# A change to a kernel

A Trainium2 kernel in raw Bass. Each change is traced through the code before it is run; then its result is given, and at the end why.

## The inputs

From the reference program:

~~~python
kernel_name = 'mk_adj_ffn_d1_adj_256_5d840a'
~~~

The reference program's inputs, by name, type and shape:

~~~text
x: float32 [4096, 256]
adj: int32 [4096, 4096]
L0_gnn_W: float32 [4, 256, 64]
L0_gnn_a: float32 [4, 128, 1]
L0_ffn_ln1_w: float32 [256]
L0_ffn_ln2_w: float32 [256]
L0_ffn_wq: float32 [256, 256]
L0_ffn_wk: float32 [128, 256]
L0_ffn_wv: float32 [128, 256]
L0_ffn_wo: float32 [256, 256]
L0_ffn_router_w: float32 [8, 256]
L0_ffn_w1: float32 [8, 682, 256]
L0_ffn_w2: float32 [8, 256, 682]
L0_ffn_w3: float32 [8, 682, 256]
~~~

## The kernel

This version passes the check below. Parts that the changes do not touch are left out, as marked.

~~~python
from contextlib import ExitStack
import numpy as np
import concourse.bass as bass
from concourse import mybir
P = 128
N = 4096
C = 256
KC = C // P
NT = N // P
CH = 512
NC = N // CH
TPC = CH // P
H = 4
D = C // H
DA = D + 1
PARTS = 3
GW = PARTS * DA
KV = 2
VW = 2 * (D + 1)
QKW = 6 * P
E = 8
HID = 682
MF = HID // P
# ... lines 24 to 37 stand in the diff
ACT = mybir.ActivationFunctionType
AX = mybir.AxisListType
F32 = mybir.dt.float32
BF16 = mybir.dt.bfloat16
U32 = mybir.dt.uint32
F32R = mybir.dt.float32r
class Pool:
    def __init__(self, nc, ctx):
        self.nc, self.ctx, self.sems = nc, ctx, []
    def sb(self, name, shape, dt=F32):
        return self.ctx.enter_context(self.nc.sbuf_tensor(name, shape, dt))
    def bank(self, name, dt=F32, banks=1):
        cols = banks * (512 if dt == F32 else 1024)
        return self.ctx.enter_context(self.nc.psum_tensor(name, [P, cols], dt))
    def sem(self, name):
        if not self.sems:
            self.ctx.callback(self.clear)
        self.sems.append(self.nc.alloc_semaphore(name=name))
        return self.sems[-1]
# ... lines 57 to 59 left out
class Chain:
    def __init__(self, eng, sem):
        self.eng, self.sem, self.n = eng, sem, 0
    def step(self, ins):
        self.n += 1
        ins.then_inc(self.sem, 1)
        self.eng.wait_ge(self.sem, self.n)
def spread(ap, axis, count):
    ap = ap.unsqueeze(axis)
    shape = list(ap.shape)
    shape[axis] = count
    return ap.to_broadcast(shape)
def inverse_root(chain, v, root, y, t, roots_out, n):
    chain.eng.wait_ge(roots_out, n)
# ... lines 74 to 78 left out
def graph_prepare(nc, io, keep):
    with ExitStack() as ctx:
# ... lines 81 to 85 left out
        ident = m.sb("gp_ident", [P, P])
# ... lines 87 to 95 left out
        wh = m.sb("gp_wh", [P, NT, H, DA])
        rows = m.sb("gp_rows", [H, N])
# ... lines 98 to 139 left out
        stored = m.sem("gp_stored")
        block = ctx.enter_context(nc.Block())
        LOADS = 5
        def run(eng, pair):
            with eng.Fori(0, NT // 2 - 1) as i:
                pair(i, False)
            pair(NT // 2 - 1, True)
# ... lines 147 to 159 left out
        def _(pe):
            pe.wait_ge(loaded, 16 * LOADS)
            for k in range(KC):
                for h in range(H):
                    for s in range(2):
                        col = k * 2 * H + (1 - s) * H + h
# ... lines 166 to 169 left out
            def turn(b, done, kept):
                pe.wait_ge(xn_done, done)
                if kept is not None:
                    pe.wait_ge(xt_kept, kept)
                for k in range(KC):
                    last = pe.transpose(ps_t[b][:, k * P:(k + 1) * P], xn[:, b, k * P:(k + 1) * P], ident[:])
                last.then_inc(xn_turned, 1)
            def pair(i, last_pair):
# ... lines 178 to 199 left out
        def _(act):
# ... lines 201 to 204 left out
            def pair(i, last):
# ... lines 206 to 252 left out
        def _(dve):
# ... lines 254 to 267 left out
            def pair(i, last):
# ... lines 269 to 299 left out
def layer_norm_tail(chain, st, mu, var, tmp, var_done, raw_var=None):
# ... lines 301 to 314 left out
    STEPS = H * NP2
# ... lines 316 to 336 left out
        rows_in = [m.sem(f"ga_rows_in{h}") for h in range(H)]
        x_in = m.sem("ga_x_in")
        turned = m.sem("ga_turned")
# ... lines 340 to 346 left out
        stored = m.sem("ga_stored")
# ... lines 348 to 385 left out
                def turn(n):
                    q, k, b = n // (NP2 // 4), n % (NP2 // 4), n % AHEAD
                    if k == 0:
                        pe.wait_ge(adj_in[q], c * 16 + 16)
                    if n >= AHEAD:
                        pe.wait_ge(no_edge_kept[n % 2], c * (NP2 // 2) + (n - AHEAD) // 2 + 1)
                    for j in range(2):
                        for it in range(TPC):
                            last = pe.transpose(ps_t[b][:, j * CH + it * P:j * CH + (it + 1) * P],
                                                nat[:, q, it, (2 * k + j) * P:(2 * k + j + 1) * P], identb[:])
                    last.then_inc(turned, 1)
# ... lines 397 to 514 left out
def products(pe, out, lhs, rhs, start=True, stop=True, shared=False):
    n = len(lhs)
    for k in range(n):
        (lh, ll), (rh, rl) = lhs[k], rhs[k]
        pe.matmul(out, lh, rh, start=start and k == 0, stop=False, skip_group_check=shared)
        pe.matmul(out, lh, rl, start=False, stop=False, skip_group_check=shared)
        last = pe.matmul(out, ll, rh, start=False, stop=stop and k == n - 1, skip_group_check=shared)
    return last
def project_qkv(nc, io, keep):
    with ExitStack() as ctx:
# ... lines 525 to 527 left out
        raw = m.sb("pq_raw", [P, KC, QKW + P])
        wh = m.sb("pq_wh", [P, KC, QKW + P], F32R)
        wl = m.sb("pq_wl", [P, KC, QKW + P], F32R)
        ln1 = m.sb("pq_ln1", [P, KC])
        ident = m.sb("pq_ident", [P, P])
# ... lines 533 to 564 left out
        turned = m.sem("pq_turned")
# ... lines 566 to 578 left out
        stored = m.sem("pq_stored")
# ... lines 580 to 582 left out
        def run(eng, chunk):
            with eng.Fori(0, NC // 2 - 1) as pair:
                for b in range(2):
                    chunk(pair * 2 + b, b, pair, False)
            for b in range(2):
                chunk(NC - 2 + b, b, NC // 2 - 1, b == 1)
        @block.sync
        def _(sp):
            def load_trig(c, b):
                sp.dma_start(trig[b][:], io["trig"][:, :, bass.ds(c * CH, CH)]).then_inc(trig_in[b], 16)
            def chunk(c, b, pair, last):
# ... lines 594 to 597 left out
                at = bass.ds(c * CH, CH)
# ... lines 599 to 627 left out
        def _(act):
            def high_part(c, b):
                act.wait_ge(turned, c + 1)
                for k in range(KC):
                    act.activation(hh[b][:, k, :], ps_t[k][:], ACT.Copy, scale=ln1[:, k:k + 1]).then_inc(hh_done, 1)
# ... lines 633 to 652 left out
        def _(pe):
            def turn(c):
                pe.wait_ge(hn_done, c * TPC + TPC)
                for k in range(KC):
                    for it in range(TPC):
                        last = pe.transpose(ps_t[k][:, it * P:(it + 1) * P], hn[:, it, k * P:(k + 1) * P], ident[:])
                last.then_inc(turned, 1)
            def chunk(c, b, pair, last_chunk):
# ... lines 661 to 663 left out
                for j in range(3):
# ... lines 665 to 668 left out
                    for s, ps in ((0, ps_a), (1, ps_b)):
                        col = slice((2 * j + s) * P, (2 * j + s + 1) * P)
# ... lines 671 to 674 left out
                for it in range(TPC):
                    tok = slice(it * P, (it + 1) * P)
# ... lines 677 to 685 left out
        def _(dve):
# ... lines 687 to 691 left out
            def low_part(c, b):
                for k in range(KC):
                    dve.wait_ge(hh_done, c * KC + (k + 1))
                    dve.scalar_tensor_tensor(hl[b][:, k, :], ps_t[k][:], ln1[:, k:k + 1], hh[b][:, k, :].bitcast(F32), ALU.mult,
                                             ALU.subtract).then_inc(hl_done, 1)
            def chunk(c, b, pair, last):
                if not last:
                    dve.wait_ge(turned, c + 1)
                    normalise(c + 1)
                dve.wait_ge(trig_in[b], pair * 16 + 16)
                dve.wait_ge(moved[b], pair * (16 * MOVES))
                for j in range(3):
# ... lines 704 to 711 left out
                    dve.tensor_tensor(ta[:, j, :], ta[:, j, :], tb[:, j, :], ALU.add).then_inc(rope_done, 1)
                    dve.wait_ge(rope_done, c * 3 + (j + 1))
                    dve.wait_ge(rh_done, c * 3 + (j + 1))
                    dve.tensor_tensor(rl[b][:, j, :], ta[:, j, :], rh[b][:, j, :].bitcast(F32), ALU.subtract).then_inc(rl_done, 1)
                dve.wait_ge(vh_done, c + 1)
                vt = va[:, bass.ds(c * TPC, TPC), :, :].rearrange("p t g d -> p (t g) d")
                dve.tensor_tensor(vt[:, :, DA:DA + D], ps_v[:].rearrange("p (t g d) -> p (t g) d", g=KV, d=D),
                                  vt[:, :, 0:D].bitcast(F32), ALU.subtract).then_inc(vl_done, 1)
            dve.wait_ge(loaded, 16 * LOADS)
            dve.wait_ge(wh_done, 1)
            dve.tensor_tensor(wl[:], raw[:], wh[:].bitcast(F32), ALU.subtract).then_inc(wl_done, 1)
# ... lines 723 to 731 left out
            dve.tensor_scalar(mean_square[:], mean_square[:], 1e-6, None, ALU.add).then_inc(ms_done, 1)
            with dve.Fori(0, NT // 4) as i:
                for b in range(4):
                    t = i * 4 + b
                    dve.tensor_scalar(y[:, bass.ds(t, 1), :], y[:, bass.ds(t, 1), :], mu[:, bass.ds(t, 1)], rstd[:, bass.ds(t, 1)],
                                      ALU.subtract, ALU.mult).then_inc(y_done, 1)
# ... lines 738 to 740 left out
            low_part(0, 0)
            run(dve, chunk)
def sequence_attention(nc, io, keep):
    with ExitStack() as ctx:
        m = Pool(nc, ctx)
        identb = m.sb("sa_identb", [P, P], BF16)
        ident = m.sb("sa_ident", [P, P])
        late_k = m.sb("sa_late_k", [P, P], BF16)
# ... lines 749 to 755 stand in the diff
        qa = [m.sb(f"sa_qa{b}", [P, CH], F32R) for b in range(3)]
        qb = [m.sb(f"sa_qb{b}", [DA, CH], F32R) for b in range(3)]
        mx = [m.sb(f"sa_mx{b}", [P, TPC, NC]) for b in range(2)]
        m4 = [m.sb(f"sa_m4{b}", [P, TPC]) for b in range(2)]
        dg = m.sb("sa_dg", [P, TPC, P], F32R)
        ph = [m.sb(f"sa_ph{b}", [P, CH], F32R) for b in range(3)]
        pl = [m.sb(f"sa_pl{b}", [P, CH], F32R) for b in range(3)]
# ... lines 763 to 765 left out
        ps_n = [m.bank(f"sa_ps_n{b}") for b in range(2)]
# ... lines 767 to 769 left out
        ps_x = m.bank("sa_ps_x")
# ... lines 771 to 786 left out
        ph_done = m.sem("sa_ph_done")
        pl_done = m.sem("sa_pl_done")
# ... lines 789 to 793 left out
        stored = [m.sem(f"sa_stored{b}") for b in range(2)]
        block = ctx.enter_context(nc.Block())
        ROUNDS = [(c, b) for c in range(NC) for b in range(2)]
        R = len(ROUNDS)
        first = [[(it, kc, CH if kc < c else (it + 1) * P) for it in range(TPC) for kc in range(c + 1)] for c, _ in ROUNDS]
        second = [[(kt, max(0, kt - c * TPC) * P) for kt in range((c + 1) * TPC)] for c, _ in ROUNDS]
        first_before = [sum(map(len, first[:n])) for n in range(R + 1)]
        second_before = [sum(map(len, second[:n])) for n in range(R + 1)]
        FIRST, SECOND = first_before[R], second_before[R]
        assert FIRST % 2 == 0
        EARLY, MARGIN, BOOST = 5, 1, 2
        def ahead(n, i):
            within, all_ = spread_at(n) - MARGIN + 1 if len(second[n]) > 4 else 1, len(first[n + 1])
            def until(i):
                return 0 if i == 0 else min(all_, BOOST + i * (all_ - BOOST) // within)
# ... lines 809 to 816 stand in the diff
            sp.wait_ge(zeros_set, 1)
            with sp.Fori(0, KV) as g:
                for n, (c, b) in enumerate(ROUNDS):
                    sp.wait_ge(y_done, g * R + (n + 1))
# ... lines 821 to 827 stand in the diff
            sp.wait_ge(blanked, 16 * KV * len(BLANKED_AT))
        @block.gpsimd
        def _(pool):
            pool.memset(onesf[:], 1.0).then_inc(ones_set, 1)
            for tile, name in ((identb, "ident"), (late_k, "late_k"), (late_q, "late_q")):
                pool.dma_start(tile[:], io[name]).then_inc(cast_in, 16)
            with pool.Fori(0, KV) as g:
                rows = bass.ds(g * D, D)
                pool.wait_ge(p_used, g * SECOND)
                def load_kv(tiles, done):
                    at = slice(tiles.start * P, tiles.stop * P)
                    pool.dma_start(ks[0:D, at], io["k_high"][rows, at]).then_inc(done, 16)
                    pool.dma_start(ks[D:P, at], io["k_low"][rows, at]).then_inc(done, 16)
                    pool.dma_start(kb[0:D, at], io["k_high"][rows, at]).then_inc(done, 16)
                    pool.dma_start(va[:, tiles], io["va"][bass.ds(g, 1), :, tiles, :].rearrange("g p t d -> (g p) t d")).then_inc(done, 16)
                load_kv(slice(0, TPC), kv_first_in)
                for n, (c, b) in enumerate(ROUNDS):
                    if n >= 3:
                        pool.wait_ge(p_used, g * SECOND + second_before[n - 2])
                    head, at = bass.ds(g * (2 * D) + b * D, D), slice(c * CH, (c + 1) * CH)
                    pool.dma_start(qa[n % 3][0:D, :], io["q_high"][head, at]).then_inc(q_in[n % 3], 16)
                    pool.dma_start(qa[n % 3][D:P, :], io["q_high"][head, at]).then_inc(q_in[n % 3], 16)
                    pool.dma_start(qb[n % 3][0:D, :], io["q_low"][head, at]).then_inc(q_in[n % 3], 16)
# ... lines 851 to 853 left out
        def _(pe):
# ... lines 855 to 857 left out
            with pe.Fori(0, KV) as g:
                def first_pass(n, some):
# ... lines 860 to 863 left out
                    for i in some:
                        it, kc, cols = first[n][i]
                        step = first_before[n] + i
                        pe.wait_ge(part_max[step % 2], g * (FIRST // 2) + step // 2)
                        ps = ps_n[step % 2]
# ... lines 869 to 879 left out
                def scores(n, i):
                    c, _ = ROUNDS[n]
                    kt, lo = second[n][i]
                    step = second_before[n] + i
                    pe.wait_ge(pl_done, g * SECOND + max(0, step - 2))
                    ps, keys = ps_s[step % 3], slice(kt * P, (kt + 1) * P)
# ... lines 886 to 890 left out
                def weigh(n, i):
                    kt, lo = second[n][i]
# ... lines 893 to 933 left out
        def _(act):
# ... lines 935 to 940 left out
            with act.Fori(0, KV) as g:
# ... lines 942 to 949 left out
                def exps(n, i):
                    lo, step = second[n][i][1], second_before[n] + i
                    act.wait_ge(full_scored, g * SECOND + (step + 1))
                    act.activation(ps_s[step % 3][:, lo:CH], ps_s[step % 3][:, lo:CH], ACT.Exp, scale=D ** -0.5).then_inc(exp_done, 1)
                def high_part(n, i):
                    lo, step = second[n][i][1], second_before[n] + i
                    act.wait_ge(exp_done, g * SECOND + (step + 1))
                    act.wait_ge(p_used, g * SECOND + max(0, step - 2))
                    act.activation(ph[step % 3][:, lo:CH], ps_s[step % 3][:, lo:CH], ACT.Copy).then_inc(ph_done, 1)
# ... lines 959 to 969 left out
        def _(dve):
            dve.memset(zeros[:], 0.0).then_inc(zeros_set, 1)
            dve.wait_ge(const_in, 16)
            with dve.Fori(0, KV) as g:
                def maxima(n, some):
                    for i in some:
                        it, kc, cols = first[n][i]
# ... lines 977 to 988 left out
                def finish(n):
# ... lines 990 to 994 left out
                    dve.tensor_tensor(yo[n % 2][:], px[:, :, 0:D], spread(rec[:], 2, D), ALU.mult).then_inc(y_done, 1)
                maxima(0, range(len(first[0])))
                shift(0)
                for n in range(R):
                    for i, (kt, lo) in enumerate(second[n]):
                        step = second_before[n] + i
                        dve.wait_ge(ph_done, g * SECOND + (step + 1))
                        dve.tensor_tensor(pl[step % 3][:, lo:CH], ps_s[step % 3][:, lo:CH], ph[step % 3][:, lo:CH].bitcast(F32),
                                          ALU.subtract).then_inc(pl_done, 1)
# ... lines 1004 to 1010 left out
def join_and_route(nc, io, keep):
    with ExitStack() as ctx:
        m = Pool(nc, ctx)
        y = keep.y
        ident = m.sb("jr_ident", [P, P])
# ... lines 1016 to 1021 left out
        ln2 = m.sb("jr_ln2", [P, KC])
        plan = m.sb("jr_plan", [P, PLAN_COLS])
        before = m.sb("jr_before", [P, P], BF16)
# ... lines 1025 to 1039 left out
        first = m.sb("jr_first", [P, NT, E])
        second = m.sb("jr_second", [P, NT, E])
        pick = m.sb("jr_pick", [P, NT, E])
        chosen = m.sb("jr_chosen", [P, NT, E], BF16)
        top = m.sb("jr_top", [P, NT])
        within = m.sb("jr_within", [P, NT, E])
# ... lines 1046 to 1052 stand in the diff
        ended = m.sb("jr_ended", [P, SLOTS, E])
        owner = m.sb("jr_owner", [P, SLOTS])
        ps_t = [[m.bank(f"jr_ps_t{b}{k}") for k in range(KC)] for b in range(2)]
        ps_y = [m.bank(f"jr_ps_y{b}") for b in range(2)]
        ps_l = m.bank("jr_ps_l")
        ps_g = m.bank("jr_ps_g")
# ... lines 1059 to 1066 left out
        expert_in = [m.sem(f"jr_expert_in{b}") for b in range(2)]
# ... lines 1068 to 1096 left out
        def _(sp):
            sp.dma_start(wo[:], io["w_o"].rearrange("(k p) o -> p k o", p=P)).then_inc(loaded, 16)
            sp.dma_start(ident[:], io["ident"]).then_inc(loaded, 16)
            sp.dma_start(wr[:], io["w_r"].rearrange("(k p) o -> p k o", p=P)).then_inc(loaded, 16)
            sp.dma_start(ln2[:], io["ln2"]).then_inc(loaded, 16)
            sp.dma_start(plan[:], io["plan"]).then_inc(loaded, 16)
# ... lines 1103 to 1134 left out
        def _(pe):
# ... lines 1136 to 1138 left out
            with pe.Fori(0, NC // 2) as i:
# ... lines 1140 to 1146 left out
                for b in range(2):
                    pe.wait_ge(ah_done, i * 2 + (b + 1))
                    pe.wait_ge(al_done, i * 2 + (b + 1))
                    for half in range(2):
                        pe.wait_ge(y2_done, i * 4 + max(0, 2 * b + half - 1))
                        for j in range(2):
                            tok = slice((2 * half + j) * P, (2 * half + j + 1) * P)
# ... lines 1154 to 1231 left out
        def _(dve):
# ... lines 1233 to 1236 left out
            with dve.Fori(0, NC // 2) as i:
# ... lines 1238 to 1242 left out
                for q in range(4):
                    dve.wait_ge(joined, i * 4 + (q + 1))
                    yt = y[:, bass.ds(i * 8 + 2 * q, 2), :]
                    dve.tensor_tensor(yt, yt, ps_y[q % 2][:].rearrange("p (t f) -> p t f", t=2), ALU.add).then_inc(y2_done, 1)
            dve.wait_ge(sq_done, NT // 2)
            dve.tensor_scalar(var[:], sq[:], 1.0 / C, 1e-6, ALU.mult, ALU.add).then_inc(ms_done, 1)
            inverse_root(chain, var[:], root[:], r2[:], tmp[:], root_done, 1)
            def normalise(c):
                tiles = slice(c * TPC, (c + 1) * TPC)
                dve.tensor_tensor(hn[:, tiles, :], y[:, tiles, :], spread(r2[:, tiles], 2, C), ALU.mult).then_inc(hn_done, 1)
            def keep_scores(c):
                dve.wait_ge(lt_turned, c + 1)
                dve.tensor_copy(lg[:, c * TPC:(c + 1) * TPC, :], ps_g[:, 0:TPC * E].rearrange("p (t e) -> p t e", e=E)).then_inc(lg_kept, 1)
# ... lines 1256 to 1270 left out
            dve.tensor_tensor(lg[:], lg[:], spread(one[:], 2, E), ALU.subtract).then_inc(shifted, 1)
# ... lines 1272 to 1283 left out
            chain.step(dve.scalar_tensor_tensor(w8[:], first[:], -2.0, w8[:], ALU.mult, ALU.add))
            choose(second)
            chain.step(dve.tensor_tensor(pick[:], second[:], first[:], ALU.add))
# ... lines 1287 to 1289 left out
            chain.step(dve.tensor_copy(of_tile[:].rearrange("p t e -> p (t e)"), ps_g[:, 0:NT * E]))
            old = of_tile
            for n in range(NT.bit_length() - 1):
                new, far = upto[n % 2], 1 << n
                chain.step(dve.tensor_copy(new[:, 0:far, :], old[:, 0:far, :]))
# ... lines 1295 to 1301 stand in the diff
            chain.step(dve.tensor_tensor(ended[:], spread(end[:], 1, SLOTS), spread(plan[:, SLOT], 2, E), ALU.is_le))
            chain.step(dve.tensor_reduce(owner[:], ended[:], AX.X, ALU.add))
# ... lines 1304 to 1310 stand in the diff
                chain.step(dve.tensor_tensor(pick[:], old[:], mine[:], ALU.mult))
                chain.step(dve.tensor_reduce(place[:], pick[:], AX.X, ALU.add))
                dve.tensor_copy(keep.place[:, r, :], place[:]).then_inc(places_done, 1)
                dve.wait_ge(places_done, r + 1)
            chain.step(dve.tensor_reduce(one[:], w8[:], AX.X, ALU.add))
            chain.step(dve.tensor_scalar(one[:], one[:], 1e-9, None, ALU.add))
            chain.step(dve.reciprocal(one[:], one[:]))
            for r, mine in enumerate((first, second)):
                chain.step(dve.tensor_tensor(pick[:], lg[:], mine[:], ALU.mult))
                chain.step(dve.tensor_reduce(top[:], pick[:], AX.X, ALU.add))
                chain.step(dve.tensor_tensor(keep.share[:, r, :], top[:], one[:], ALU.mult))
            dve.wait_ge(expert_high, 1)
            dve.tensor_tensor(keep.wl[0][:], keep.raw[0][:], keep.wh[0][:].bitcast(F32), ALU.subtract).then_inc(expert_low, 1)
def gather_expert(pool, io, keep, slot):
# ... lines 1325 to 1349 stand in the diff
        xl_done = m.sem("ex_xl_done")
        expert_in = [m.sem(f"ex_expert_in{b}") for b in range(2)]
        high_split = m.sem("ex_high_split")
        low_split = m.sem("ex_low_split")
        up_done = m.sem("ex_up_done")
        silu_done = m.sem("ex_silu_done")
# ... lines 1356 to 1523 stand in the diff
        m = Pool(nc, ctx)
        y = keep.y
        got = [[m.sb(f"cb_got{b}{r}", [P, C]) for r in range(2)] for b in range(RING)]
        row_in = [[m.sem(f"cb_row_in{b}{r}") for r in range(2)] for b in range(RING)]
        half = m.sem("cb_half")
        added = m.sem("cb_added")
        stored = m.sem("cb_stored")
        block = ctx.enter_context(nc.Block())
        @block.gpsimd
        def _(pool):
            for t in range(NT):
                if t >= RING:
                    pool.wait_ge(added, t - RING + 1)
                for r in range(2):
                    pool.indirect_dma_start(got[t % RING][r][:], None, io["expert_rows"],
                                            bass.IndirectOffsetOnAxis(keep.place[:, r, t:t + 1], 0)).then_inc(row_in[t % RING][r], 16)
        @block.vector
        def _(dve):
            for t in range(NT):
                for r, done in enumerate((half, added)):
                    dve.wait_ge(row_in[t % RING][r], 16 * (t // RING + 1))
                    if r == 1:
                        dve.wait_ge(half, t + 1)
                    dve.scalar_tensor_tensor(y[:, t, :], got[t % RING][r][:], keep.share[:, r, t:t + 1], y[:, t, :],
                                             ALU.mult, ALU.add).then_inc(done, 1)
        @block.sync
        def _(sp):
            for c in range(NC):
                sp.wait_ge(added, (c + 1) * TPC)
                to = io["out"][c * CH:(c + 1) * CH, :].rearrange("(t p) f -> p t f", p=P)
                sp.dma_start(to, y[:, c * TPC:(c + 1) * TPC, :]).then_inc(stored, 16)
            sp.wait_ge(stored, 16 * NC)
class Keep:
    pass
# ... lines 1558 to 1564 stand in the diff
    scratch(nc, io)
    keep = Keep()
    with ExitStack() as ctx:
        g = Pool(nc, ctx)
        keep.s1 = g.sb("s1", [P, NT, H])
        keep.s2 = g.sb("s2", [P, NT, H])
        keep.e1 = g.sb("e1", [P, NT, H])
        keep.f1 = g.sb("f1", [P, NT, H])
        keep.mean = g.sb("mean_wh", [P, C])
        keep.ge = g.sb("ge", [P, NT * H, GW], BF16)
        keep.gf = g.sb("gf", [P, NT * H, GW], BF16)
        graph_prepare(nc, io, keep)
        graph_attention(nc, io, keep)
    keep = Keep()
    with ExitStack() as ctx:
        g = Pool(nc, ctx)
        keep.y = g.sb("y", [P, NT, C])
        project_qkv(nc, io, keep)
        sequence_attention(nc, io, keep)
        keep.place = g.sb("place", [P, 2, NT], U32)
        keep.share = g.sb("share", [P, 2, NT])
        keep.owner_row = g.sb("owner_row", [P, SLOTS], U32)
        keep.raw = [g.sb(f"expert_raw{b}", [P, EW]) for b in range(2)]
        keep.wh = [g.sb("expert_high0", [P, EW], F32R)]
        keep.wl = [g.sb("expert_low0", [P, EW], F32R)]
# ... lines 1590 to 1594 left out
def lay_out(inputs):
    def given(name):
        return np.asarray(inputs[name])
    def turned(w):
# ... lines 1599 to 1606 left out
    up = np.zeros((E, C, UPW), w1.dtype)
    for t in range(MF):
        rows = slice(t * P, (t + 1) * P)
# ... lines 1610 to 1613 left out
    down = np.zeros((E, MT * P, C), w2.dtype)
    down[:, :HID] = w2.transpose(0, 2, 1)
    w_experts = np.zeros((E, P, EW), w1.dtype)
    for k in range(KC):
        w_experts[:, :, k * UPW:(k + 1) * UPW] = up[:, k * P:(k + 1) * P]
    w_experts[:, :, KC * UPW:KC * UPW + MT * C] = down.reshape(E, MT, P, C).transpose(0, 2, 1, 3).reshape(E, P, MT * C)
    inv_freq = 1.0 / 10000.0 ** (np.arange(0, D, 2, dtype=np.float32) / D)
    freqs = np.outer(np.arange(N, dtype=np.float32), inv_freq)
    emb = np.concatenate([freqs, freqs], axis=-1)
    cos, sin = np.cos(emb).T, np.sin(emb).T
    sin = np.concatenate([-sin[:D // 2], sin[D // 2:]])
    trig = np.stack([np.tile(cos, (P // D, 1)), np.tile(sin, (P // D, 1))], axis=1).astype(np.float32)
# ... lines 1626 to 1632 stand in the diff
    arrays = {
        "x": given("x"),
        "adj": given("adj"),
        "w_cat": w.transpose(1, 0, 2).reshape(C, C),
        "w_t": w.transpose(0, 2, 1),
        "a_t": a.reshape(H, 2, D).transpose(2, 0, 1).reshape(D, 2 * H),
        "w_qkv": np.concatenate(pieces, axis=1),
        "ln1": given("L0_ffn_ln1_w").reshape(KC, P).T,
        "ln2": given("L0_ffn_ln2_w").reshape(KC, P).T,
# ... lines 1642 to 1658 left out
    io = {name: nc.dram_tensor(name, a.shape, mybir.dt.from_np(a.dtype), kind="ExternalInput").ap() for name, a in arrays.items()}
# ... lines 1660 to 1662 left out
~~~

## The check

Each version is built for the chip and then run in the instruction-level simulator with its race detector on. The run must end, and the outputs must be finite and agree with the reference within bounds. A version can fail by a data race, a semaphore race, a deadlock, NaN or inf, wrong values, a read of memory that it has not written, or a refusal by the build. The simulator fills memory that was never written with NaN and refuses most reads of bytes that still belong to an earlier tile. The race detector takes semaphore waits and drains, with what follows from them, as order. Queue order serves between TensorE's matmuls and transposes, except in the row-tile case below; on another engine it does not order a compute instruction's write after an earlier compute instruction's read, whatever the distance. It also counts as data races, when nothing orders them, two engines on one PSUM bank and 32-partition quadrant, reads included; two matmuls from different row tiles of one tiling mode into one bank and quadrant; and two Pool instructions in which different Q7 cores both read or both write the same 16 partitions, the cores being counted from each operand's start partition. A wait on an engine's compute instruction covers its earlier compute instructions. Most reads of SBUF or PSUM bytes last written under another tensor's name are refused, padding included.

## Change 1, to the kernel above

~~~diff
--- before.py
+++ after.py
@@ -24,14 +24,15 @@
 MR = HID - MF * P
 UPW = MF * 2 * P + 64 + MR
 MT = MF + 1
-PIECES = MT - 1
-EW = (KC * UPW + MT * C + PIECES - 1) // PIECES * PIECES
-SLOTS = 2 * N // CH + E - 1
+EW = KC * UPW + MT * C
+TOK = 256
+NS = N // TOK
+SLOTS = 2 * N // TOK + E - 1
 RANK = slice(0, E)
-EDGES = slice(E, E + NC)
-UPTO = slice(E + NC, E + NC + E * E)
-SLOT = slice(E + NC + E * E, E + NC + E * E + SLOTS)
-ROW = slice(E + NC + E * E + SLOTS, E + NC + E * E + SLOTS + 1)
+EDGES = slice(E, E + NS)
+UPTO = slice(E + NS, E + NS + E * E)
+SLOT = slice(E + NS + E * E, E + NS + E * E + SLOTS)
+ROW = slice(E + NS + E * E + SLOTS, E + NS + E * E + SLOTS + 1)
 PLAN_COLS = ROW.stop
 SLOPE = 0.2
 ALU = mybir.AluOpType
@@ -749,7 +750,7 @@
         late_q = m.sb("sa_late_q", [P, P], BF16)
         onesf = m.sb("sa_onesf", [P, P])
         ones = m.sb("sa_ones", [P, DA], F32R)
-        zeros = m.sb("sa_zeros", [P, SLOTS * CH * C // (P * 4)])
+        zeros = m.sb("sa_zeros", [P, SLOTS * TOK * C // (P * 6)])
         ks = m.sb("sa_ks", [P, N], F32R)
         kb = m.sb("sa_kb", [DA, N], F32R)
         va = m.sb("sa_va", [P, NT, VW], F32R)
@@ -809,8 +810,8 @@
             return range(until(i), until(i + 1))
         def spread_at(n):
             return len(second[n]) - (EARLY if len(second[n]) > 4 else 3)
-        BLANKED_AT = (7, 11)
-        BLANK = SLOTS * CH // KV // len(BLANKED_AT)
+        BLANKED_AT = (7, 9, 11)
+        BLANK = SLOTS * TOK // KV // len(BLANKED_AT)
         @block.sync
         def _(sp):
             sp.dma_start(ident[:], io["ident"]).then_inc(const_in, 16)
@@ -821,7 +822,7 @@
                     sp.dma_start(io["ya"][c * CH:(c + 1) * CH, bass.ds(g * (2 * D) + b * D, D)].rearrange("(t p) d -> p t d", p=P),
                                  yo[n % 2][:]).then_inc(stored[n % 2], 16)
                     if n in BLANKED_AT:
-                        at = g * (SLOTS * CH // KV) + BLANKED_AT.index(n) * BLANK
+                        at = g * (SLOTS * TOK // KV) + BLANKED_AT.index(n) * BLANK
                         sp.dma_start(io["sorted_rows"][bass.ds(at, BLANK), :].rearrange("(p r) f -> p (r f)", p=P), zeros[:]).then_inc(blanked, 16)
             for b in range(2):
                 sp.wait_ge(stored[b], 8 * KV * R)
@@ -1046,7 +1047,7 @@
         of_tile = m.sb("jr_of_tile", [P, NT, E])
         upto = [m.sb(f"jr_upto{b}", [P, NT, E]) for b in range(2)]
         place = m.sb("jr_place", [P, NT])
-        over = m.sb("jr_over", [P, E, NC])
+        over = m.sb("jr_over", [P, E, NS])
         slots = m.sb("jr_slots", [P, E])
         sums = m.sb("jr_sums", [P, E, E])
         end = m.sb("jr_end", [P, E])
@@ -1295,7 +1296,7 @@
                 chain.step(dve.tensor_tensor(new[:, far:, :], old[:, far:, :], old[:, 0:NT - far, :], ALU.add))
                 old = new
             count = old[:, NT - 1, :]
-            chain.step(dve.tensor_tensor(over[:], spread(count, 2, NC), spread(plan[:, EDGES], 1, E), ALU.is_gt))
+            chain.step(dve.tensor_tensor(over[:], spread(count, 2, NS), spread(plan[:, EDGES], 1, E), ALU.is_gt))
             chain.step(dve.tensor_reduce(slots[:], over[:], AX.X, ALU.add))
             chain.step(dve.tensor_tensor(sums[:], spread(slots[:], 1, E), plan[:, UPTO].rearrange("p (a b) -> p a b", b=E), ALU.mult))
             chain.step(dve.tensor_reduce(end[:], sums[:], AX.X, ALU.add))
@@ -1304,7 +1305,7 @@
             chain.step(dve.tensor_scalar(owner[:], owner[:], E - 1.0, float(P), ALU.min, ALU.mult))
             dve.tensor_tensor(keep.owner_row[:], owner[:], plan[:, ROW].to_broadcast([P, SLOTS]), ALU.add).then_inc(owners_done, 1)
             chain.step(dve.tensor_tensor(end[:], end[:], slots[:], ALU.subtract))
-            chain.step(dve.scalar_tensor_tensor(old[:], spread(end[:], 1, NT), float(CH), old[:], ALU.mult, ALU.add))
+            chain.step(dve.scalar_tensor_tensor(old[:], spread(end[:], 1, NT), float(TOK), old[:], ALU.mult, ALU.add))
             chain.step(dve.tensor_tensor(old[:], old[:], of_tile[:], ALU.subtract))
             chain.step(dve.tensor_tensor(old[:].rearrange("p t e -> p (t e)"), old[:].rearrange("p t e -> p (t e)"), ps_l[:, 0:NT * E], ALU.add))
             for r, mine in enumerate((first, second)):
@@ -1325,25 +1326,28 @@
     return pool.indirect_dma_start(keep.raw[slot % 2][:], None, io["w_experts"],
                                    bass.IndirectOffsetOnAxis(keep.owner_row[:, slot:slot + 1], 0))
 def experts(nc, io, keep):
-    PIECE = EW // PIECES
-    TURN_AT = MT - 3
+    TT = TOK // P
+    UNITS = MT // 2
+    STEPS = SLOTS * UNITS
+    PER_SLOT = 2 * UNITS
     with ExitStack() as ctx:
         m = Pool(nc, ctx)
         ident = m.sb("ex_ident", [P, P])
         ln2 = m.sb("ex_ln2", [P, KC])
-        rows = [m.sb(f"ex_rows{b}", [P, TPC, C]) for b in range(2)]
-        xh = [m.sb(f"ex_xh{b}", [P, KC, CH], F32R) for b in range(2)]
-        xl = [m.sb(f"ex_xl{b}", [P, KC, CH], F32R) for b in range(2)]
-        silu = [m.sb(f"ex_silu{b}", [P, CH]) for b in range(2)]
-        prod = [m.sb(f"ex_prod{b}", [P, CH]) for b in range(2)]
-        ph = [m.sb(f"ex_ph{b}", [P, CH], F32R) for b in range(3)]
-        pl = [m.sb(f"ex_pl{b}", [P, CH], F32R) for b in range(3)]
-        out = [m.sb(f"ex_out{b}", [P, TPC, C]) for b in range(2)]
+        rows = [m.sb(f"ex_rows{b}", [P, TT, C]) for b in range(2)]
+        xh = [m.sb(f"ex_xh{b}", [P, KC, TOK], F32R) for b in range(2)]
+        xl = [m.sb(f"ex_xl{b}", [P, KC, TOK], F32R) for b in range(2)]
+        silu = [m.sb(f"ex_silu{b}", [P, 2, TOK]) for b in range(2)]
+        prod = [m.sb(f"ex_prod{b}", [P, 2, TOK]) for b in range(2)]
+        ph = [m.sb(f"ex_ph{b}", [P, 2, TOK], F32R) for b in range(3)]
+        pl = [m.sb(f"ex_pl{b}", [P, 2, TOK], F32R) for b in range(3)]
+        out = [m.sb(f"ex_out{b}", [P, TT, C]) for b in range(2)]
         ps_g = [m.bank(f"ex_ps_g{b}") for b in range(2)]
         ps_u = [m.bank(f"ex_ps_u{b}") for b in range(2)]
-        ps_o = [m.bank(f"ex_ps_o{b}") for b in range(TPC // 2)]
-        ps_x = [m.bank(f"ex_ps_x{k}") for k in range(KC)]
+        ps_o = m.bank("ex_ps_o")
+        ps_x = m.bank("ex_ps_x")
         loaded = m.sem("ex_loaded")
+        blank = m.sem("ex_blank")
         rows_in = [m.sem(f"ex_rows_in{b}") for b in range(2)]
         turned = m.sem("ex_turned")
         xh_done = m.sem("ex_xh_done")
@@ -1356,168 +1360,195 @@
         prod_done = m.sem("ex_prod_done")
         ph_done = m.sem("ex_ph_done")
         pl_done = m.sem("ex_pl_done")
-        used = m.sem("ex_used")
-        out_act = m.sem("ex_out_act")
-        out_dve = m.sem("ex_out_dve")
+        down_done = m.sem("ex_down_done")
+        out_done = m.sem("ex_out_done")
         stored = [m.sem(f"ex_stored{b}") for b in range(2)]
         block = ctx.enter_context(nc.Block())
-        assert MT % 2 == 0 and MT % 3 == 0
-        assert SLOTS % 2 == 1
+        assert MT % 2 == 0
+        def cols(mt):
+            return P if mt < MF else 64 + MR
         def tall(mt):
             return P if mt < MF else MR
-        def run(eng, slot):
-            with eng.Fori(0, SLOTS // 2) as pair:
-                for b in range(2):
-                    slot(pair * 2 + b, b, pair, False)
-            slot(SLOTS - 1, 0, SLOTS // 2, True)
+        def up_weights(w, j):
+            first, last = 2 * j, 2 * j + 1
+            lo, hi = first * 2 * P, last * 2 * P + (2 * P if last < MF else 64 + MR)
+            return w[:, 0:KC * UPW].rearrange("p (k c) -> p k c", k=KC)[:, :, lo:hi]
+        def down_weights(w, j):
+            return w[:, KC * UPW + 2 * j * C:KC * UPW + (2 * j + 2) * C]
+        def two(tile):
+            return tile[:].rearrange("p (t f) -> p t f", t=2)
         @block.sync
         def _(sp):
-            def load(s, b):
-                sp.dma_start(rows[b][:], io["sorted_rows"][bass.ds(s * CH, CH), :].rearrange("(t p) f -> p t f", p=P)).then_inc(rows_in[b], 16)
-            def slot(s, b, pair, last):
-                if not last:
-                    sp.wait_ge(turned, s * KC)
-                    load(s + 1, 1 - b)
-                sp.wait_ge(out_act, s + 1)
-                sp.wait_ge(out_dve, s + 1)
-                sp.dma_start(io["expert_rows"][bass.ds(s * CH, CH), :].rearrange("(t p) f -> p t f", p=P), out[b][:]).then_inc(stored[b], 16)
+            def load(s):
+                sp.dma_start(rows[s % 2][:], io["sorted_rows"][s * TOK:(s + 1) * TOK, :].rearrange("(t p) f -> p t f", p=P)).then_inc(rows_in[s % 2], 16)
             sp.dma_start(ident[:], io["ident"]).then_inc(loaded, 16)
             sp.dma_start(ln2[:], io["ln2"]).then_inc(loaded, 16)
-            load(0, 0)
-            run(sp, slot)
-            sp.wait_ge(stored[0], 16 * (SLOTS // 2 + 1))
+            load(0)
+            load(1)
+            for s in range(SLOTS):
+                if s + 2 < SLOTS:
+                    sp.wait_ge(turned, s + 1)
+                    load(s + 2)
+                sp.wait_ge(out_done, s + 1)
+                sp.dma_start(io["expert_rows"][s * TOK:(s + 1) * TOK, :].rearrange("(t p) f -> p t f", p=P), out[s % 2][:]).then_inc(stored[s % 2], 16)
+            sp.wait_ge(stored[0], 16 * ((SLOTS + 1) // 2))
             sp.wait_ge(stored[1], 16 * (SLOTS // 2))
         @block.gpsimd
         def _(pool):
+            for b in range(2):
+                pool.memset(prod[b][:], 0.0).then_inc(blank, 1)
             for s in range(2, SLOTS):
-                pool.wait_ge(low_split, (s - 2) * PIECES)
+                if s > 2:
+                    pool.wait_ge(low_split, (s - 2) * PER_SLOT)
                 if s >= 4:
                     pool.wait_ge(expert_in[s % 2], 16 * (s // 2 - 1))
                 gather_expert(pool, io, keep, s).then_inc(expert_in[s % 2], 16)
         @block.tensor
         def _(pe):
-            def turn(s, b, pair, k):
-                if k == 0:
-                    pe.wait_ge(rows_in[b], pair * 16 + 16)
-                for it in range(TPC):
-                    last = pe.transpose(ps_x[k][:, it * P:(it + 1) * P], rows[b][:, it, k * P:(k + 1) * P], ident[:])
+            def turn(s):
+                pe.wait_ge(rows_in[s % 2], 16 * (s // 2 + 1))
+                if s > 0:
+                    pe.wait_ge(xl_done, s)
+                for k in range(KC):
+                    for it in range(TT):
+                        last = pe.transpose(ps_x[:, k * TOK + it * P:k * TOK + (it + 1) * P], rows[s % 2][:, it, k * P:(k + 1) * P], ident[:])
                 last.then_inc(turned, 1)
-            def up(b, mt):
-                if mt < MF:
-                    parts = ((ps_g[mt % 2][:], mt * 2 * P, P), (ps_u[mt % 2][:], (mt * 2 + 1) * P, P))
-                else:
-                    parts = ((ps_g[mt % 2][0:64 + MR, :], mt * 2 * P, 64 + MR),)
-                for ps, at, cols in parts:
-                    last = products(pe, ps, [(keep.wh[b][:, k * UPW + at:k * UPW + at + cols],
-                                              keep.wl[b][:, k * UPW + at:k * UPW + at + cols]) for k in range(KC)],
-                                    [(xh[b][:, k, :], xl[b][:, k, :]) for k in range(KC)])
+            def up(u):
+                s, j = u // UNITS, u % UNITS
+                b = s % 2
+                if j == 0:
+                    pe.wait_ge(xl_done, s + 1)
+                if s > 0:
+                    pe.wait_ge(low_split, (s - 1) * PER_SLOT + 2 * j + 1)
+                if u >= 2:
+                    pe.wait_ge(prod_done, u - 1)
+                for half in range(2):
+                    mt = 2 * j + half
+                    at = slice(half * TOK, (half + 1) * TOK)
+                    parts = ((ps_g, mt * 2 * P), (ps_u, (mt * 2 + 1) * P)) if mt < MF else ((ps_g, mt * 2 * P),)
+                    for ps, col in parts:
+                        n = cols(mt)
+                        last = products(pe, ps[u % 2][0:n, at], [(keep.wh[b][:, k * UPW + col:k * UPW + col + n],
+                                                                  keep.wl[b][:, k * UPW + col:k * UPW + col + n]) for k in range(KC)],
+                                        [(xh[b][:, k, :], xl[b][:, k, :]) for k in range(KC)])
                 last.then_inc(up_done, 1)
-            def down(b, mt):
-                n, at = tall(mt), KC * UPW + mt * C
-                for it in range(TPC):
-                    tok = slice(it * P, (it + 1) * P)
-                    last = products(pe, ps_o[it // 2][:, (it % 2) * C:(it % 2 + 1) * C], [(ph[mt % 3][0:n, tok], pl[mt % 3][0:n, tok])],
-                                    [(keep.wh[b][0:n, at:at + C], keep.wl[b][0:n, at:at + C])],
-                                    start=mt == 0 and it % 2 == 0, stop=mt == MT - 1, shared=True)
-                last.then_inc(used, 1)
-            def slot(s, b, pair, last):
-                for mt in range(MT):
-                    if mt + 1 < MT:
-                        pe.wait_ge(prod_done, s * MT + mt)
-                        up(b, mt + 1)
-                    elif not last:
-                        pe.wait_ge(low_split, s * PIECES + PIECES)
-                        pe.wait_ge(xl_done, s * KC + 2 * KC)
-                        pe.wait_ge(prod_done, s * MT + mt)
-                        up(1 - b, 0)
-                    if mt == TURN_AT and not last:
-                        for k in range(KC):
-                            turn(s + 1, 1 - b, pair + b, k)
-                    if mt == 0:
-                        pe.wait_ge(out_act, s)
-                        pe.wait_ge(out_dve, s)
-                    pe.wait_ge(pl_done, s * MT + (mt + 1))
-                    down(b, mt)
+            def down(u):
+                s, j = u // UNITS, u % UNITS
+                b = s % 2
+                pe.wait_ge(pl_done, u + 1)
+                if s > 0:
+                    pe.wait_ge(low_split, (s - 1) * PER_SLOT + 2 * j + 2)
+                    if j == 0:
+                        pe.wait_ge(out_done, s)
+                for half in range(2):
+                    mt = 2 * j + half
+                    n, at = tall(mt), KC * UPW + mt * C
+                    for it in range(TT):
+                        tok = slice(it * P, (it + 1) * P)
+                        last = products(pe, ps_o[:, it * C:(it + 1) * C], [(ph[u % 3][0:n, half, tok], pl[u % 3][0:n, half, tok])],
+                                        [(keep.wh[b][0:n, at:at + C], keep.wl[b][0:n, at:at + C])],
+                                        start=mt == 0 and it == 0, stop=mt == MT - 1, shared=True)
+                last.then_inc(down_done, 1)
             pe.wait_ge(loaded, 32)
-            for k in range(KC):
-                turn(0, 0, 0, k)
-            pe.wait_ge(xl_done, KC)
-            up(0, 0)
-            run(pe, slot)
+            turn(0)
+            up(0)
+            up(1)
+            for u in range(STEPS):
+                s, j = u // UNITS, u % UNITS
+                if j == 0 and s + 1 < SLOTS:
+                    turn(s + 1)
+                if u + 2 < STEPS:
+                    up(u + 2)
+                down(u)
         @block.scalar
         def _(act):
-            def hidden(base, mt):
-                act.wait_ge(up_done, base + (mt + 1))
-                if mt < MF:
-                    act.activation(silu[mt % 2][:], ps_g[mt % 2][:], ACT.Silu).then_inc(silu_done, 1)
+            def split_rows(s):
+                act.wait_ge(turned, s + 1)
+                for k in range(KC):
+                    act.activation(xh[s % 2][:, k, :], ps_x[:, k * TOK:(k + 1) * TOK], ACT.Copy, scale=ln2[:, k:k + 1]).then_inc(xh_done, 1)
+            def gate(u):
+                j = u % UNITS
+                act.wait_ge(up_done, u + 1)
+                if 2 * j + 1 < MF:
+                    act.activation(silu[u % 2][:], two(ps_g[u % 2]), ACT.Silu).then_inc(silu_done, 2)
                 else:
-                    act.activation(silu[mt % 2][64:64 + MR, :], ps_g[mt % 2][0:MR, :], ACT.Silu).then_inc(silu_done, 1)
-                act.wait_ge(prod_done, base + (mt + 1))
-                act.activation(ph[mt % 3][0:tall(mt), :], prod[mt % 2][0:tall(mt), :], ACT.Copy).then_inc(ph_done, 1)
-            def split_rows(s, b, k):
-                act.wait_ge(turned, s * KC + (k + 1))
-                act.activation(xh[b][:, k, :], ps_x[k][:], ACT.Copy, scale=ln2[:, k:k + 1]).then_inc(xh_done, 1)
-            def slot(s, b, pair, last):
-                for mt in range(MT):
-                    if mt > 0:
-                        hidden(s * MT, mt)
-                    if mt < PIECES and not last:
-                        if mt == 0:
-                            act.wait_ge(used, s * MT)
-                            act.wait_ge(expert_in[1 - b], pair * 16 + 16 * b)
-                        at = slice(mt * PIECE, (mt + 1) * PIECE)
-                        act.activation(keep.wh[1 - b][:, at], keep.raw[1 - b][:, at], ACT.Copy).then_inc(high_split, 1)
-                    if mt == TURN_AT + 1 and not last:
-                        for k in range(KC):
-                            split_rows(s + 1, 1 - b, k)
-                if not last:
-                    hidden(s * MT + MT, 0)
-                act.wait_ge(used, s * MT + MT)
-                act.wait_ge(stored[b], pair * 16)
-                act.activation(out[b][:, 0:2, :], ps_o[0][:].rearrange("p (t f) -> p t f", t=2), ACT.Copy).then_inc(out_act, 1)
+                    act.activation(silu[u % 2][:, 0, :], ps_g[u % 2][:, 0:TOK], ACT.Silu).then_inc(silu_done, 1)
+                    act.activation(silu[u % 2][64:64 + MR, 1, :], ps_g[u % 2][0:MR, TOK:2 * TOK], ACT.Silu).then_inc(silu_done, 1)
+            def high_part(u):
+                act.wait_ge(prod_done, u + 1)
+                if u >= 3:
+                    act.wait_ge(down_done, u - 2)
+                act.activation(ph[u % 3][:], prod[u % 2][:], ACT.Copy).then_inc(ph_done, 1)
+            def split_weights(s, j):
+                b = s % 2
+                if s >= 2:
+                    act.wait_ge(expert_in[b], 16 * (s // 2))
+                    act.wait_ge(up_done, (s - 2) * UNITS + j + 1)
+                    act.wait_ge(down_done, (s - 2) * UNITS + j + 1)
+                act.activation(up_weights(keep.wh[b], j), up_weights(keep.raw[b], j), ACT.Copy).then_inc(high_split, 1)
+                act.activation(down_weights(keep.wh[b], j), down_weights(keep.raw[b], j), ACT.Copy).then_inc(high_split, 1)
+            def keep_out(s):
+                act.wait_ge(down_done, (s + 1) * UNITS)
+                if s >= 2:
+                    act.wait_ge(stored[s % 2], 16 * (s // 2))
+                act.activation(out[s % 2][:], two(ps_o), ACT.Copy).then_inc(out_done, 1)
             act.wait_ge(loaded, 32)
-            for k in range(KC):
-                split_rows(0, 0, k)
-            hidden(0, 0)
-            run(act, slot)
+            act.wait_ge(blank, 2)
+            split_rows(0)
+            gate(0)
+            high_part(0)
+            for u in range(STEPS):
+                s, j = u // UNITS, u % UNITS
+                if j == 0 and s > 0:
+                    keep_out(s - 1)
+                if j == 0 and s + 1 < SLOTS:
+                    split_rows(s + 1)
+                if u + 1 < STEPS:
+                    gate(u + 1)
+                if s + 1 < SLOTS:
+                    split_weights(s + 1, j)
+                if u + 1 < STEPS:
+                    high_part(u + 1)
+            keep_out(SLOTS - 1)
         @block.vector
         def _(dve):
-            def hidden(base, mt):
-                n = tall(mt)
-                dve.wait_ge(silu_done, base + (mt + 1))
-                if mt < MF:
-                    dve.tensor_tensor(prod[mt % 2][:], silu[mt % 2][:], ps_u[mt % 2][:], ALU.mult).then_inc(prod_done, 1)
+            def split_rows(s):
+                for k in range(KC):
+                    dve.wait_ge(xh_done, s * KC + (k + 1))
+                    last = dve.scalar_tensor_tensor(xl[s % 2][:, k, :], ps_x[:, k * TOK:(k + 1) * TOK], ln2[:, k:k + 1],
+                                                    xh[s % 2][:, k, :].bitcast(F32), ALU.mult, ALU.subtract)
+                last.then_inc(xl_done, 1)
+            def gated(u):
+                j = u % UNITS
+                dve.wait_ge(silu_done, 2 * (u + 1))
+                if 2 * j + 1 < MF:
+                    dve.tensor_tensor(prod[u % 2][:], silu[u % 2][:], two(ps_u[u % 2]), ALU.mult).then_inc(prod_done, 1)
                 else:
-                    dve.tensor_tensor(prod[mt % 2][0:MR, :], silu[mt % 2][64:64 + MR, :], ps_g[mt % 2][64:64 + MR, :],
+                    dve.tensor_tensor(prod[u % 2][:, 0, :], silu[u % 2][:, 0, :], ps_u[u % 2][:, 0:TOK], ALU.mult)
+                    dve.tensor_tensor(prod[u % 2][0:MR, 1, :], silu[u % 2][64:64 + MR, 1, :], ps_g[u % 2][64:64 + MR, TOK:2 * TOK],
                                       ALU.mult).then_inc(prod_done, 1)
-                dve.wait_ge(ph_done, base + (mt + 1))
-                dve.tensor_tensor(pl[mt % 3][0:n, :], prod[mt % 2][0:n, :], ph[mt % 3][0:n, :].bitcast(F32),
-                                  ALU.subtract).then_inc(pl_done, 1)
-            def split_rows(s, b, k):
-                dve.wait_ge(xh_done, s * KC + (k + 1))
-                dve.scalar_tensor_tensor(xl[b][:, k, :], ps_x[k][:], ln2[:, k:k + 1], xh[b][:, k, :].bitcast(F32),
-                                         ALU.mult, ALU.subtract).then_inc(xl_done, 1)
-            def slot(s, b, pair, last):
-                for mt in range(MT):
-                    if mt > 0:
-                        hidden(s * MT, mt)
-                    if mt < PIECES and not last:
-                        at = slice(mt * PIECE, (mt + 1) * PIECE)
-                        dve.wait_ge(high_split, s * PIECES + (mt + 1))
-                        dve.tensor_tensor(keep.wl[1 - b][:, at], keep.raw[1 - b][:, at], keep.wh[1 - b][:, at].bitcast(F32),
-                                          ALU.subtract).then_inc(low_split, 1)
-                    if mt == TURN_AT + 1 and not last:
-                        for k in range(KC):
-                            split_rows(s + 1, 1 - b, k)
-                if not last:
-                    hidden(s * MT + MT, 0)
-                dve.wait_ge(used, s * MT + MT)
-                dve.wait_ge(stored[b], pair * 16)
-                dve.tensor_copy(out[b][:, 2:TPC, :], ps_o[1][:].rearrange("p (t f) -> p t f", t=2)).then_inc(out_dve, 1)
-            for k in range(KC):
-                split_rows(0, 0, k)
-            hidden(0, 0)
-            run(dve, slot)
+            def low_part(u):
+                dve.wait_ge(ph_done, u + 1)
+                dve.tensor_tensor(pl[u % 3][:], prod[u % 2][:], ph[u % 3][:].bitcast(F32), ALU.subtract).then_inc(pl_done, 1)
+            def split_weights(s, j):
+                b = s % 2
+                for n, of in enumerate((up_weights, down_weights)):
+                    dve.wait_ge(high_split, (s - 1) * PER_SLOT + 2 * j + n + 1)
+                    dve.tensor_tensor(of(keep.wl[b], j), of(keep.raw[b], j), of(keep.wh[b], j).bitcast(F32), ALU.subtract).then_inc(low_split, 1)
+            dve.wait_ge(blank, 2)
+            split_rows(0)
+            gated(0)
+            low_part(0)
+            for u in range(STEPS):
+                s, j = u // UNITS, u % UNITS
+                if j == 0 and s + 1 < SLOTS:
+                    split_rows(s + 1)
+                if u + 1 < STEPS:
+                    gated(u + 1)
+                if s + 1 < SLOTS:
+                    split_weights(s + 1, j)
+                if u + 1 < STEPS:
+                    low_part(u + 1)
 def combine(nc, io, keep):
     RING = 4
     with ExitStack() as ctx:
@@ -1558,7 +1589,7 @@
 def scratch(nc, io):
     for name, shape in (("s1_rows", [H, N]), ("x1", [N, C]), ("q_high", [C, N]), ("q_low", [C, N]), ("k_high", [KV * D, N]),
                         ("k_low", [KV * D, N]), ("va", [KV, P, NT, VW]), ("ya", [N, C]),
-                        ("sorted_rows", [SLOTS * CH, C]), ("expert_rows", [SLOTS * CH, C])):
+                        ("sorted_rows", [SLOTS * TOK, C]), ("expert_rows", [SLOTS * TOK, C])):
         if name not in io:
             io[name] = nc.dram_tensor(name, shape, F32, kind="Internal").ap()
 def build(nc, io):
@@ -1626,7 +1657,7 @@
     row = np.arange(P)
     plan = np.zeros((P, PLAN_COLS), np.float32)
     plan[:, RANK] = E - np.arange(E)
-    plan[:, EDGES] = CH * np.arange(NC)
+    plan[:, EDGES] = TOK * np.arange(NS)
     plan[:, UPTO] = np.tril(np.ones((E, E))).reshape(1, E * E)
     plan[:, SLOT] = np.arange(SLOTS)
     plan[:, ROW] = row[:, None]
~~~

### Trace

1. The diff in order.
 - Constants: `EW` 4310 -> 4308; `TOK`=256, `NS`=16, `SLOTS` 23 -> 39; plan slices use `NS`.
 - `zeros` shape, `BLANKED_AT`, `BLANK`, `at`: blanking of `sorted_rows`.
 - Router: `over` [P,8,16], `spread(count, 2, NS)`, `float(TOK)`.
 - `experts` tiles: `rows`, `xh`, `xl`, `silu`, `prod`, `ph`, `pl`, `out` are resized. `ps_o` and `ps_x` become one bank each. `blank`, `down_done`, `out_done` are new; `used`, `out_act`, `out_dve` are gone.
 - `experts` queues: all five are rewritten, with units of two hidden tiles and static loops.
 - `scratch` shapes and the `EDGES` data.

2. Constants. MF=5, MR=42, UPW=1386, MT=6, so EW=2772+1536=4308. The host fills exactly `KC * UPW + MT * C` columns. SLOTS=8192/256+7=39, the most that the sum of ceil(count/256) over eight experts can reach. An expert holds at most 4096 tokens, and edges 0..3840 count up to 16. `plan[:, EDGES]` has 16 columns on both sides. These agree.

3. Blanking. `zeros` has 39*256*256/768=3328 columns. BLANK=9984//2//3=1664 rows, and 1664*256/128=3328. Three pieces make 4992 and two groups 9984, which is every row. The final wait is 16*2*3=96. Does any row stay unwritten and give NaN? No: all 9984 rows are blanked.

4. Space. In `experts`, `rows`, `xh`, `xl`, `silu`, `prod`, `ph`, `pl` and `out` all stay equal or shrink, and PSUM uses 2+2+1+1=6 banks. Router growth is about 1 KiB per partition and the total there cannot be formed; `zeros` shrinks.

5. Weight slices. `up_weights` gives 0:512, 512:1024, 1024:1386 for j=0,1,2, in both k blocks; `down_weights` gives 512 columns each. Together they cover all 4308 columns. Slot 0 comes from the router's `expert_low`. Slot 1 is split by `split_weights(1, j)` at u=0,1,2, before `up(3)`, which waits `low_split` >= 1. `down(3)` waits for 2. Slot 38 follows the same count: `up(114)` waits 37*6+1=223, the first low split of slot 38. That closes.

6. Raw buffers. Pool gathers slot 2 into `raw[0]` at once; `raw[0]` was already split in the router. Slot 3 waits `low_split` >= 6, which is all of slot 1. For slot 2, ACT waits `expert_in[0]` >= 16, then `up_done` and `down_done` >= j+1 before it overwrites `wh[0]`; DVE follows through `high_split`. No open reuse is found.

7. PSUM groups. `up` runs half 0 to completion before half 1 sets `start` in the same bank; per the Trainium skill's PSUM page, this clears bits and not data, so half 0 stands. `ps_o` has `start` only at mt=0, it=0. At it=1 the bits are clear and the matmul overwrites, after which both halves accumulate. Values are right here. For mt=5 the contraction is 42 rows from partition 0, so the matmuls share a row start.

8. Unwritten `prod` rows. At j=2 only `prod[...][0:MR, 1, :]` is written of half 1, while `high_part` reads all 128 rows. Rows 42.. hold either an older product or zero from `pool.memset(prod[b][:], 0.0)`, and ACT and DVE both wait `blank` >= 2. `down` takes only `[0:n]`. Closed.

9. Gate counts. For j=0,1 one Silu adds 2; for j=2 two Silus add 1 each. DVE waits 2*(u+1), so at j=2 it reads `ps_g` only after both. An increment of 2 on a compute instruction sits beside the Trainium skill's overview rule "compute semaphores by 1". Whether the builder refuses it is not shown, so it stays a small risk of refusal and cannot decide.

10. Reuse of `prod[u % 2]`. Is the write in `gated(u+2)` ordered after the read in `low_part(u)` on the same DVE queue? `low_part(u+1)` waits `ph_done` >= u+2. ACT's `high_part(u+1)` waited `prod_done` >= u+2, raised by `gated(u+1)`, which comes after `low_part(u)`. A wait covers earlier instructions, so this holds. `ph[u % 3]` is held by `down_done` >= u-2, and `pl` follows through `ph_done`.

11. Deadlock, first trips. PE runs `turn(0)`, `up(0)`, `up(1)`. `up(0)` needs `xl_done` 1, from DVE's `split_rows(0)`. At u=0, `turn(1)` needs rows 1 (loaded at start) and `xl_done` 1; `up(2)` needs `prod_done` 1; `down(0)` needs `pl_done` 1. At u=3, `keep_out(0)` needs `down_done` 3 (from u=2), and `down(3)` needs `out_done` 1. `turn(2)` needs `xl_done` 2, which DVE raised in its step 0. A middle step u=57 (s=19): `keep_out(18)` needs 57, already raised by `down(56)`. At the end, `keep_out(38)` needs 117. No cycle.

12. `xh` reuse. `split_rows(s+1)` follows `turned` s+2, and PE issued `turn(s+1)` after `up(3s+1)`, so slot s-1's matmuls are covered. `rows[s % 2]` is reloaded after `turned` s+1. `out` waits `stored`.

13. The single `ps_x` bank. PE writes `ps_x[:, k * TOK + it * P:...]`, columns 0:256 for k=0 and 256:512 for k=1, all in one 2 KiB bank. ACT runs, with no wait between the two:
 `act.activation(xh[s % 2][:, k, :], ps_x[:, k * TOK:(k + 1) * TOK], ...).then_inc(xh_done, 1)`.
 DVE runs `dve.wait_ge(xh_done, s * KC + (k + 1))`, then reads `ps_x[:, k * TOK:(k + 1) * TOK]`.
 Can ACT's k=1 read and DVE's k=0 read coincide? For s=0, ACT's k=0 raises `xh_done` to 1. DVE's wait is >= 1, so its k=0 read of columns 0:256 may start. ACT goes straight on to k=1 and reads columns 256:512 of the same bank, on all four quadrants. DVE k=0 does not wait for `xh_done` 2, and ACT k=1 waits on nothing from DVE. No path orders the pair in either direction.

14. Does anything rescue it? The removed code had `ps_x = [m.bank(...) for k in range(KC)]`, so ACT on k=1 and DVE on k=0 touched different banks. That separation went with this change. The Trainium skill's PSUM page says that ScalarE-read with VectorE-read on one bank and quadrant raises `PSUM_COLLISION`, disjoint columns included. The check counts it too.

15. Other shared banks. `ps_o` is read by ACT alone, after `down_done`, and PE rewrites it after `out_done`. `ps_u` is read by DVE after the unit's one or two Silus. `ps_g[u % 2]` is rewritten only after `prod_done` >= u-1. None of these has two engines open at once.

16. Weighing. The unordered ACT/DVE pair on `ps_x` stands at slot 0, in the first rows split of `experts`, and repeats for all 39 slots. It needs no special timing to be unordered. Arithmetic, counts and reuse otherwise close, and the increment of 2 leaves a slight chance of refusal. The forecast is a PSUM bank conflict reported as a data race.

Verdict before the run: it fails with a data race (chance of passing: 4 in 100).

### Result

The version failed with a data race.

~~~text
PsumBankConflict: PSUM bank conflict (core 0): DVE READ(ex_ps_x) and the earlier Activation READ(ex_ps_x) both use PSUM bank 5, partitions 0-31, and nothing orders them: the earlier instruction is Activation instruction #2608 and engine DVE is only synchronized with Activation instructions through #2607.
Prior Instruction I-19787 : ACT Activation out=[dt.float32r@ex_xh0_set+256:[[512, 128], [1, 256]]] in=[dt.float32@ex_ps_x_set+256:[[512, 128], [1, 256]], 0, dt.float32@ex_ln2_set+1:[[2, 128], [1, 1]], 0] func=ActivationFunctionType.Copy  update:S[ex_xh_done]++1
Current Instruction I-21203 : DVE TensorScalarPtr wait:S[ex_xh_done]>=1 out=[dt.float32r@ex_xl0_set:[[512, 128], [1, 256]]] in=[dt.float32@ex_ps_x_set:[[512, 128], [1, 256]], dt.float32@ex_ln2_set:[[2, 128], [1, 1]], dt.float32@ex_xh0_set:[[512, 128], [1, 256]]] op0=AluOpType.mult reverse0=False op1=AluOpType.subtract reverse1=False apply_transpose=False is_tensor_scalar_addr=False is_scalar_tensor_tensor=True is_tensor_tensor_scan=False negate_second_output=False 
~~~

## Trying a fix

Step 13 found this fault. The Activation READ is #2608, the k=1 half of `ex_ps_x` (offset 256). The DVE READ is the k=0 half, ordered only through #2607 by `S[ex_xh_done]>=1`. DVE must wait for both ACT reads before its first one.

~~~diff
--- before.py
+++ after.py
@@ -1514,6 +1514,6 @@
         def _(dve):
             def split_rows(s):
+                dve.wait_ge(xh_done, (s + 1) * KC)
                 for k in range(KC):
-                    dve.wait_ge(xh_done, s * KC + (k + 1))
                     last = dve.scalar_tensor_tensor(xl[s % 2][:, k, :], ps_x[:, k * TOK:(k + 1) * TOK], ln2[:, k:k + 1],
                                                     xh[s % 2][:, k, :].bitcast(F32), ALU.mult, ALU.subtract)
~~~

For slot s, DVE now starts after `xh_done` reaches 2*(s+1), hence after both ACT reads. ACT's next reads follow `turned`, whose `turn` waits for `xl_done`, so the other direction is closed. Both ACT reads wait on nothing from DVE in the same split, so no cycle arises, and no space is added. The run stopped in the first bank conflict, so a later fault in units, weights or routing could still show; the printed counts close. Chance of passing: 85 in 100.

The patched version passed the check.

The run confirms that one wait for both ACT reads removes the conflict and that nothing behind it fails the check; it was not run on a chip. The patch cures the fault: the two engines are now ordered on the merged bank, which stays. It gives up the overlap of DVE's k=0 instruction with ACT's k=1 copy. A bank per k would also mend it, since step 4 counts six of eight banks.

## Why change 1 failed

The rule is stated by the message and by the Trainium skill's PSUM page: two engines on one bank and quadrant conflict, reads and disjoint columns included. Before the change `ps_x[k]` gave each k its own bank, so the staggered waits on `xh_done` were enough.

On a chip the run would go wrong if the reads overlap: the page reports status 1004 and mostly wrong data for colliding readers. Not run there.

The trace in hindsight. The forecast was right. Step 13 decided it.

Two side claims are false. Step 5 places the slot 1 splits "at u=0,1,2, before `up(3)`": PE issues `up(3)` at its u=1 and waits for `low_split` 1 only, the first up part; later parts have later waits. Step 8 says rows 42.. hold "either an older product or zero": unit 0 writes all of `prod[0]` before unit 2, and unit 1 writes `prod[1]` before unit 5, so at j=2 they always hold an older product.

The patched version settles step 9's doubt about an increment of 2 for the build and simulator, and the unformed router space total of step 4.

To carry over. When per-k PSUM tiles are merged into one bank, check every pair of engines that walk the k values in a staggered way: a wait on the k=0 increment does not order the other engine's k=1 read, and disjoint columns do not help.
